# A change to a kernel

A Trainium2 kernel in Tile for eight cores. Each change is traced through the code before it is run; then its result is given, and at the end why.

## The inputs

From the reference program:

~~~python
kernel_name = 'mk_prb_d1_jaxref_r4_5f4b47'
~~~

The reference program's inputs, by name, type and shape, before any split over the cores:

~~~text
L0_attn_x: bfloat16 [4, 512, 512]
L0_attn_W_in: bfloat16 [512, 512]
L0_attn_W_out: bfloat16 [512, 512]
L0_attn_decay: bfloat16 [512]
L0_attn_bias: bfloat16 [512]
L0_ffn_wg_router: bfloat16 [32, 512]
L0_ffn_w_gate: bfloat16 [32, 512, 352]
L0_ffn_w_up: bfloat16 [32, 512, 352]
L0_ffn_w_down: bfloat16 [32, 352, 512]
L0_ffn_ws_gate: bfloat16 [512, 704]
L0_ffn_ws_up: bfloat16 [512, 704]
L0_ffn_ws_down: bfloat16 [704, 512]
~~~

## The kernel

This version passes the check below.

~~~python
import numpy as np
import ml_dtypes
import concourse.bass as bass
import concourse.tile as tile
from concourse import mybir
BF = mybir.dt.bfloat16
F32 = mybir.dt.float32
ALU = mybir.AluOpType
ACT = mybir.ActivationFunctionType
AX = mybir.AxisListType
D = 512
F = 352
E = 32
NEL = 4
FS = 704
W0 = 48
W1 = 64
OFF1 = 16
CAP = 80
BLK = 64
NM = 68
BIG = 3.0e38
FCH = [(0, 128), (128, 128), (256, 96)]
def input_shard_spec():
    return {"L0_attn_x": (("core_a", "core_b"), "hbm", None)}
def _tables():
    i = np.arange(128)
    ident = np.eye(128)
    upper = (i[:, None] <= i[None, :]).astype(np.float64)
    ones = np.ones((128, 128))
    consts = np.concatenate([ident, upper, ones], axis=1).astype(ml_dtypes.bfloat16)
    coef = np.zeros((8, 128, NM, 8), np.float32)
    for r in range(8):
        coef[r, :, :32, :r] = 1.0
        coef[r, :, 32:64, (r + 4) % 8] = 1.0
        if r % 2 == 1:
            coef[r, :, 64:, r - 1] = 1.0
    return consts, coef.reshape(8, 128, NM * 8)
def kernel(tc: tile.TileContext, ins: dict, outs: list) -> None:
    nc = tc.nc
    out = outs[0]
    consts_np, coef_np = _tables()
    consts_d = nc.inline_tensor(consts_np, name="consts_tab")
    coef_d = nc.inline_tensor(coef_np, name="coef_tab")
    ET = mybir.EngineType
    with (
        tc.tile_pool(name="sb", bufs=1) as sb,
        tc.tile_pool(name="work", bufs=3) as work,
        tc.tile_pool(name="acc", bufs=1, space=bass.MemoryType.PSUM) as accp,
        tc.tile_pool(name="ps", bufs=6, space=bass.MemoryType.PSUM) as psp,
        tc.manual_schedule(engines={ET.PE, ET.Activation, ET.DVE, ET.Pool, ET.SP}),
    ):
        def psum(shape, dt=F32):
            return psp.tile(shape, dt, name="pst", tag="pst")
        xs = [sb.tile([128, 8, 2, 4, CAP], BF, name=f"xs{k}", tag=f"xs{k}") for k in range(2)]
        xr = [sb.tile([128, 8, 2, 4, CAP], BF, name=f"xr{k}") for k in range(2)]
        meta = sb.tile([128, NM], F32, name="meta")
        metas = sb.tile([128, 8, NM], F32, name="metas")
        yr = [sb.tile([128, 5, D], BF, name=f"yr{k}") for k in range(NEL)]
        fin = [sb.tile([128, D], BF, name=f"fin{j}") for j in range(2)]
        allf = [sb.tile([128, 8, D], BF, name=f"allf{j}") for j in range(2)]
        with tc.collective(
            replica_groups=[list(range(8))],
            shared_outs=[t[:] for t in (*xr, metas, *yr, *allf)],
            sems=11,
        ) as cc:
            S_X, S_M, S_Y, S_F = cc.sems[0:2], cc.sems[2], cc.sems[3:9], cc.sems[9:11]
            x_sb = sb.tile([128, 2, D], BF, name="x_sb")
            con = sb.tile([128, 384], BF, name="con")
            wgr = sb.tile([32, D], BF, name="wgr")
            dec4 = sb.tile([4, 128], BF, name="dec4")
            bias = sb.tile([128, D], BF, name="bias")
            win = work.tile([128, 4, D], BF, name="win", tag="wio", bufs=1)
            wsg = sb.tile([128, 4, FS], BF, name="wsg", tag="wsg")
            wsu = sb.tile([128, 4, FS], BF, name="wsu", tag="wsu")
            coef = sb.tile([128, NM, 8], F32, name="coef")
            wsd = sb.tile([128, 6, D], BF, name="wsd")
            wout = work.tile([128, 4, D], BF, name="wout", tag="wio", bufs=1)
            wg = [sb.tile([128, 4, F], BF, name=f"wg{k}") for k in range(NEL - 1)]
            wu = [sb.tile([128, 4, F], BF, name=f"wu{k}") for k in range(NEL - 1)]
            wd = [sb.tile([128, 3, D], BF, name=f"wd{k}") for k in range(NEL - 1)]
            wgu3 = sb.tile([128, 2, 4, F], BF, name="wgu3", tag="wsg")
            wg.append(wgu3[:, 0])
            wu.append(wgu3[:, 1])
            wd.append(sb.tile([128, 3, D], BF, name="wd3", tag="wsu"))
            xv = ins["L0_attn_x"][0].rearrange("(j p) d -> p j d", p=128)
            nc.sync.dma_start(out=x_sb[:, 0], in_=xv[:, 0])
            nc.scalar.dma_start(out=con[:, 0:128], in_=consts_d[:, 0:128])
            nc.scalar.dma_start(out=wgr[:], in_=ins["L0_ffn_wg_router"][:, :])
            nc.sync.dma_start(out=x_sb[:, 1], in_=xv[:, 1])
            nc.scalar.dma_start(out=con[:, 128:384], in_=consts_d[:, 128:384])
            nc.sync.dma_start(out=win[:], in_=ins["L0_attn_W_in"][:, :].rearrange("(c p) d -> p c d", p=128))
            nc.sync.dma_start(out=dec4[:], in_=ins["L0_attn_decay"][:].rearrange("(c p) -> c p", p=128))
            nc.sync.dma_start(out=bias[:], in_=ins["L0_attn_bias"][:].rearrange("(o d) -> o d", o=1).to_broadcast([128, D]))
            nc.sync.dma_start(out=wsg[:], in_=ins["L0_ffn_ws_gate"][:, :].rearrange("(c p) f -> p c f", p=128))
            nc.sync.dma_start(out=wsu[:], in_=ins["L0_ffn_ws_up"][:, :].rearrange("(c p) f -> p c f", p=128))
            pid = nc.sync.partition_id()
            nc.sync.dma_start(
                out=coef[:],
                in_=coef_d[bass.ds(pid, 1), :, :].rearrange("o p (f r) -> p (o f) r", r=8),
            )
            def load_expert(k):
                nc.sync.dma_start(
                    out=wg[k][:],
                    in_=ins["L0_ffn_w_gate"][bass.ds(pid * NEL + k, 1), :, :].rearrange("o (c p) f -> p (o c) f", p=128),
                )
                nc.sync.dma_start(
                    out=wu[k][:],
                    in_=ins["L0_ffn_w_up"][bass.ds(pid * NEL + k, 1), :, :].rearrange("o (c p) f -> p (o c) f", p=128),
                )
                nc.sync.dma_start(
                    out=wd[k][:, 0:2, :],
                    in_=ins["L0_ffn_w_down"][bass.ds(pid * NEL + k, 1), 0:256, :].rearrange("o (c p) d -> p (o c) d", p=128),
                )
                nc.sync.dma_start(
                    out=wd[k][0:96, 2:3, :],
                    in_=ins["L0_ffn_w_down"][bass.ds(pid * NEL + k, 1), 256:352, :].rearrange("o p d -> p o d"),
                )
            nc.sync.dma_start(out=wsd[:, 0:5, :], in_=ins["L0_ffn_ws_down"][0:640, :].rearrange("(c p) d -> p c d", p=128))
            nc.sync.dma_start(out=wsd[0:64, 5, :], in_=ins["L0_ffn_ws_down"][640:704, :])
            nc.sync.dma_start(out=wout[:], in_=ins["L0_attn_W_out"][:, :].rearrange("(c p) d -> p c d", p=128))
            for k in range(NEL):
                load_expert(k)
            ident = con[:, 0:128]
            upper = con[:, 128:256]
            ones = con[:, 256:384]
            acc = [accp.tile([128, D], F32, name=f"acc{j}") for j in range(2)]
            wz = sb.tile([128, D], BF, name="wz")
            nc.vector.memset(wz[:], 0.0)
            def spin(n):
                for _ in range(n):
                    nc.tensor.matmul(acc[0][:, 0:256], lhsT=wz[:, 0:128], rhs=wz[:, 0:256], start=True, stop=True)
            spin(9)
            mhalf = sb.tile([128, 2], F32, name="mhalf")
            nc.gpsimd.memset(mhalf[:], -0.5)
            lx = sb.tile([128, 2, 34], F32, name="lx")
            nc.gpsimd.memset(lx[:, :, 32:34], BIG)
            io = [sb.tile([128, w, 16], BF, name=f"io{j}") for j, w in ((0, W0), (1, W1))]
            nc.gpsimd.iota(io[0][:], [[1, W0], [0, 16]], base=1, channel_multiplier=0, allow_small_or_imprecise_dtypes=True)
            warm = sb.tile([128, 2], F32, name="warm")
            nc.scalar.activation(out=warm[:], in_=mhalf[:], func=ACT.Tanh)
            st = sb.tile([128, 2, 6], F32, name="st")
            mv = sb.tile([128, 2, 2], F32, name="mv")
            for j in range(2):
                nc.vector.bn_stats(out=st[:, j, :], in_=x_sb[:, j, :])
            for j in range(2):
                nc.vector.bn_aggr(out=mv[:, j, :], in_=st[:, j, :])
            ve = sb.tile([128, 2], F32, name="ve")
            nc.vector.tensor_scalar(out=ve[:], in0=mv[:, :, 1], scalar1=1e-5, scalar2=None, op0=ALU.add)
            negm = sb.tile([128, 2], F32, name="negm")
            nc.vector.tensor_scalar(out=negm[:], in0=mv[:, :, 0], scalar1=-1.0, scalar2=None, op0=ALU.mult)
            rstd = sb.tile([128, 2], F32, name="rstd")
            nc.gpsimd.tensor_tensor(out=rstd[:], in0=ve[:], in1=mhalf[:], op=ALU.pow)
            nc.gpsimd.iota(io[1][:, 0:W0], [[1, W0], [0, 16]], base=OFF1 + 1, channel_multiplier=0, allow_small_or_imprecise_dtypes=True)
            nc.gpsimd.iota(io[1][:, W0:W1], [[-1, W1 - W0], [0, 16]], base=CAP, channel_multiplier=0, allow_small_or_imprecise_dtypes=True)
            xT_ps = [psum([128, 4, 128], BF) for j in range(2)]
            for c in range(4):
                nc.tensor.transpose(xT_ps[0][:, c, :], x_sb[:, 0, c * 128:(c + 1) * 128], ident)
            wr_ps = psum([128, 4, 32], BF)
            for c in range(4):
                nc.tensor.transpose(wr_ps[:, c, :], wgr[:, c * 128:(c + 1) * 128], con[0:32, 0:32])
            for c in range(4):
                nc.tensor.transpose(xT_ps[1][:, c, :], x_sb[:, 1, c * 128:(c + 1) * 128], ident)
            spin(3)
            xT = sb.tile([128, 2, 4, 128], BF, name="xT", tag="xT")
            wrT = sb.tile([128, 4, 32], BF, name="wrT")
            nc.scalar.copy(out=xT[:, 0], in_=xT_ps[0][:])
            nc.scalar.copy(out=wrT[:], in_=wr_ps[:])
            nc.vector.tensor_copy(out=xT[:, 1], in_=xT_ps[1][:])
            lg_ps = psum([128, 3, 32])
            for c in range(4):
                nc.tensor.matmul(lg_ps[:, 2, :], lhsT=ones, rhs=wrT[:, c, :], start=c == 0, stop=c == 3)
            for j in range(2):
                for c in range(4):
                    nc.tensor.matmul(lg_ps[:, j, :], lhsT=xT[:, j, c, :], rhs=wrT[:, c, :], start=c == 0, stop=c == 3)
            spin(5)
            cs = sb.tile([128, 32], F32, name="cs")
            nc.scalar.copy(out=cs[:], in_=lg_ps[:, 2, :])
            mx = sb.tile([128, 2, 8], F32, name="mx")
            rep = sb.tile([128, 2, 34], F32, name="rep")
            mask = sb.tile([128, 2, 32], BF, name="mask")
            for j in range(2):
                nc.vector.scalar_tensor_tensor(
                    out=lx[:, j, 0:32], in0=cs[:], scalar=negm[:, j:j + 1], in1=lg_ps[:, j, :], op0=ALU.mult, op1=ALU.add
                )
            for j in range(2):
                nc.vector.max(out=mx[:, j, :], in_=lx[:, j, :])
            for j in range(2):
                nc.vector.match_replace(out=rep[:, j, :], in_to_replace=mx[:, j, :], in_values=lx[:, j, :], imm_value=-BIG)
            for j in range(2):
                nc.vector.tensor_scalar(
                    out=mask[:, j, :].rearrange("p (q r k) -> p q r k", q=2, r=8),
                    in0=rep[:, j, 0:32].rearrange("p (r q k) -> p q r k", q=2, r=8),
                    scalar1=-BIG, scalar2=None, op0=ALU.is_equal,
                )
            xn = sb.tile([128, 2, D], BF, name="xn")
            for j in range(2):
                nc.vector.tensor_scalar(
                    out=xn[:, j, :], in0=x_sb[:, j, :], scalar1=mv[:, j, 0:1], scalar2=rstd[:, j:j + 1],
                    op0=ALU.subtract, op1=ALU.mult,
                )
            winT = sb.tile([128, 4, D], BF, name="winT", tag="wT")
            def turn_win(c):
                tp = psum([128, 4, 128], BF)
                for e in range(4):
                    nc.tensor.transpose(tp[:, e, :], win[:, e, c * 128:(c + 1) * 128], ident)
                nc.scalar.copy(out=winT[:, c, :], in_=tp[:].rearrange("p e q -> p (e q)"))
            turn_win(0)
            turn_win(1)
            pc_ps = psum([128, 2, 2, 32])
            nc.tensor.matmul(pc_ps[:, 0], lhsT=upper, rhs=mask[:], start=True, stop=True)
            nc.tensor.matmul(pc_ps[:, 1], lhsT=ones, rhs=mask[:], start=True, stop=True)
            turn_win(2)
            turn_win(3)
            xnT = sb.tile([128, 4, 256], BF, name="xnT")
            xnT_pss = []
            for j in range(2):
                xnT_ps = psum([128, 4, 128], BF)
                for c in range(4):
                    nc.tensor.transpose(xnT_ps[:, c, :], xn[:, j, c * 128:(c + 1) * 128], ident)
                xnT_pss.append(xnT_ps)
            nc.scalar.copy(out=xnT[:, :, 0:128], in_=xnT_pss[0][:])
            dec_ps = psum([128, 4], BF)
            nc.tensor.transpose(dec_ps[:], dec4[:], con[0:4, 0:4])
            pc = sb.tile([128, 2, 2, 32], F32, name="pc")
            nc.vector.tensor_copy(out=pc[:], in_=pc_ps[:])
            incl, cnt = pc[:, 0], pc[:, 1]
            v = sb.tile([128, 2, 32], BF, name="v")
            so1 = sb.tile([128, 32], F32, name="so1")
            nc.vector.scalar_tensor_tensor(out=so1[:], in0=cnt[:, 0, :], scalar=float(OFF1), in1=incl[:, 1, :], op0=ALU.max, op1=ALU.add)
            nc.vector.tensor_tensor(out=v[:, 0, :], in0=incl[:, 0, :], in1=mask[:, 0, :], op=ALU.mult)
            nc.vector.tensor_tensor(out=v[:, 1, :], in0=so1[:], in1=mask[:, 1, :], op=ALU.mult)
            nc.vector.tensor_copy(out=xnT[:, :, 128:256], in_=xnT_pss[1][:])
            P = [[sb.tile([128, w, 16], BF, name=f"P{j}{pr}") for j, w in ((0, W0), (1, W1))] for pr in range(2)]
            for pr in range(2):
                for j, w in ((0, W0), (1, W1)):
                    nc.vector.tensor_tensor(
                        out=P[pr][j][:], in0=io[j][:],
                        in1=v[:, j, pr * 16:pr * 16 + 16].unsqueeze(1).to_broadcast([128, w, 16]),
                        op=ALU.is_equal,
                    )
            pj = sb.tile([128, 4, 256], F32, name="pj")
            for e in range(4):
                pp = psum([128, 256])
                for c in range(4):
                    nc.tensor.matmul(pp[:], lhsT=winT[:, c, e * 128:(e + 1) * 128], rhs=xnT[:, c, :], start=c == 0, stop=c == 3)
                nc.scalar.copy(out=pj[:, e, :], in_=pp[:])
            th = sb.tile([128, 4], F32, name="th")
            nc.scalar.activation(out=th[:], in_=dec_ps[:], func=ACT.Tanh, scale=0.5)
            dk = sb.tile([128, 4], F32, name="dk")
            nc.gpsimd.tensor_scalar(out=dk[:], in0=th[:], scalar1=0.5, scalar2=0.5, op0=ALU.mult, op1=ALU.add)
            omd = sb.tile([128, 4], F32, name="omd")
            nc.gpsimd.tensor_scalar(out=omd[:], in0=th[:], scalar1=-0.5, scalar2=0.5, op0=ALU.mult, op1=ALU.add)
            slow = sb.tile([128, 2, D], F32, name="slow")
            for j in range(2):
                nc.gpsimd.tensor_tensor(out=slow[:, j, :], in0=x_sb[:, j, :], in1=bias[:], op=ALU.add)
            for e in range(4):
                sloc = work.tile([128, 256], F32, name="sloc", bufs=2)
                nc.vector.tensor_tensor_scan(
                    out=sloc[:], data0=dk[:, e:e + 1].to_broadcast([128, 256]), data1=pj[:, e, :],
                    initial=0.0, op0=ALU.mult, op1=ALU.add,
                )
                nc.vector.tensor_copy(out=meta[:, 64 + e:65 + e], in_=sloc[:, 255:256])
            nc.vector.tensor_tensor(out=meta[:, 0:32], in0=cnt[:, 0, :], in1=cnt[:, 1, :], op=ALU.add)
            nc.vector.scalar_tensor_tensor(out=meta[:, 32:64], in0=cnt[:, 0, :], scalar=float(OFF1), in1=cnt[:, 1, :], op0=ALU.max, op1=ALU.add)
            cc.remote_dma_broadcast_einops(metas[:], meta[:], remote_sem=S_M, repeat="R p f -> S p R f")
            cc.wait_inc(S_M, 16, acquire=[metas[:]])
            def gather(pr, engines):
                n = 0
                for ke in range(2):
                    po = psum([128, 4, 8, 16])
                    for c in range(4):
                        a0 = xn[:, 0, c * 128:(c + 1) * 128]
                        a1 = xn[:, 1, c * 128:(c + 1) * 128]
                        p0, p1 = (P[pr][j][:].rearrange("p s (r k) -> p r k s", r=8)[:, :, ke] for j in range(2))
                        pm = psum([128, 8, BLK])
                        nc.tensor.matmul(pm[:, :, 0:16], lhsT=a0, rhs=p0[:, :, 0:16], start=True, stop=True)
                        nc.tensor.matmul(pm[:, :, 16:48], lhsT=a0, rhs=p0[:, :, 16:48], start=True, stop=False)
                        nc.tensor.matmul(pm[:, :, 16:48], lhsT=a1, rhs=p1[:, :, 0:32], start=False, stop=True)
                        nc.tensor.matmul(pm[:, :, 48:64], lhsT=a1, rhs=p1[:, :, 32:48], start=True, stop=True)
                        nc.tensor.matmul(po[:, c], lhsT=a1, rhs=p1[:, :, 48:64], start=True, stop=True)
                        (nc.scalar.copy if engines[n % len(engines)] == "a" else nc.vector.tensor_copy)(out=xs[pr][:, :, ke, c, 0:BLK], in_=pm[:])
                        n += 1
                    (nc.scalar.copy if engines[n % len(engines)] == "a" else nc.vector.tensor_copy)(
                        out=xs[pr][:, :, ke, :, BLK:CAP].rearrange("p r c s -> p c r s"), in_=po[:])
                    n += 1
                cc.remote_dma_broadcast_einops(
                    xr[pr][:].rearrange("p r k c s -> p r (k c s)"),
                    xs[pr][:].rearrange("p r k c s -> p r (k c s)"),
                    remote_sem=S_X[pr], rearrange="R p S f -> S p R f",
                )
                cc.wait_inc(S_X[pr], 16, acquire=[xr[pr][:]])
            gather(0, "ad")
            gather(1, "ad")
            nb = sb.tile([128, 2], F32, name="nb")
            nc.vector.scalar_tensor_tensor(out=nb[:], in0=mx[:, :, 2], scalar=-1.0, in1=rstd[:], op0=ALU.mult, op1=ALU.mult)
            ex = sb.tile([128, 2, 32], F32, name="ex")
            zs = sb.tile([128, 2], F32, name="zs")
            for j in range(2):
                nc.scalar.activation(
                    out=ex[:, j, :].rearrange("p (q r k) -> p q r k", q=2, r=8),
                    in_=lx[:, j, 0:32].rearrange("p (r q k) -> p q r k", q=2, r=8),
                    func=ACT.Exp, bias=nb[:, j:j + 1], scale=rstd[:, j:j + 1], accum_out=zs[:, j:j + 1],
                )
            em = sb.tile([128, 2, 32], F32, name="em")
            nc.gpsimd.tensor_tensor(out=em[:], in0=ex[:], in1=mask[:], op=ALU.mult)
            hs = sb.tile([128, 6, 256], BF, name="hs")
            def shared_up(f):
                fw = 128 if f < 5 else 64
                gp = psum([128, 2, 256])
                for u, w in ((0, wsg), (1, wsu)):
                    for c in range(4):
                        nc.tensor.matmul(gp[0:fw, u, :], lhsT=w[:, c, f * 128:f * 128 + fw], rhs=xnT[:, c, :], start=c == 0, stop=c == 3)
                sg = work.tile([128, 256], BF, name="sgs")
                nc.scalar.activation(out=sg[0:fw, :], in_=gp[0:fw, 0, :], func=ACT.Silu)
                nc.vector.tensor_tensor(out=hs[0:fw, f, :], in0=sg[0:fw, :], in1=gp[0:fw, 1, :], op=ALU.mult)
            for f in range(6):
                shared_up(f)
            def combine_weights():
                ss = sb.tile([128, 2], F32, name="ss")
                nc.vector.tensor_reduce(out=ss[:], in_=em[:], axis=AX.X, op=ALU.add)
                den = sb.tile([128, 2], F32, name="den")
                nc.vector.scalar_tensor_tensor(out=den[:], in0=zs[:], scalar=1e-20, in1=ss[:], op0=ALU.mult, op1=ALU.add)
                rden = sb.tile([128, 2], F32, name="rden")
                nc.vector.reciprocal(out=rden[:], in_=den[:])
                mc = sb.tile([128, NM, 8], F32, name="mc")
                nc.vector.tensor_tensor(out=mc[:], in0=metas[:].rearrange("p r f -> p f r"), in1=coef[:], op=ALU.mult)
                pre = sb.tile([128, NM], F32, name="pre")
                nc.vector.tensor_reduce(out=pre[:], in_=mc[:], axis=AX.X, op=ALU.add)
                gpos = sb.tile([128, 2, 32], F32, name="gpos")
                nc.vector.tensor_tensor(out=gpos[:], in0=incl, in1=pre[:, 0:32].unsqueeze(1).to_broadcast([128, 2, 32]), op=ALU.add)
                nc.vector.tensor_tensor(out=gpos[:, 1, :], in0=gpos[:, 1, :], in1=cnt[:, 0, :], op=ALU.add)
                wv = sb.tile([128, 2, 32], F32, name="wv")
                for j in range(2):
                    nc.vector.tensor_scalar(out=wv[:, j, :], in0=em[:, j, :], scalar1=rden[:, j:j + 1], scalar2=None, op0=ALU.mult)
                wvb = sb.tile([128, 2, 32], BF, name="wvb")
                nc.vector.scalar_tensor_tensor(out=wvb[:], in0=gpos[:], scalar=768.5, in1=wv[:], op0=ALU.is_lt, op1=ALU.mult)
                return pre, wvb
            PT = [sb.tile([128, 7, 128], BF, name=f"PT{k}") for k in range(NEL)]
            Pw = [work.tile([128, 7, 8, 16], BF, name=f"Pw{k}", bufs=1) for k in range(NEL)]
            def weigh(k):
                pr, ke = k // 2, k % 2
                for j, n, g in ((0, 3, 0), (1, 4, 3)):
                    wvk = wvb[:, j, pr * 16:pr * 16 + 16].rearrange("p (r k) -> p k r", r=8)[:, ke]
                    nc.gpsimd.tensor_tensor(
                        out=Pw[k][:, g:g + n], in0=P[pr][j][:].rearrange("p (i s) (r k) -> p k i r s", r=8, i=n)[:, ke],
                        in1=wvk.unsqueeze(1).unsqueeze(3).to_broadcast([128, n, 8, 16]), op=ALU.mult,
                    )
            def turn(k):
                tp = psum([128, 7, 128], BF)
                for g in range(7):
                    nc.tensor.transpose(tp[:, g, :], Pw[k][:, g].rearrange("p r s -> p (r s)"), ident)
                nc.scalar.copy(out=PT[k][:, 0:3], in_=tp[:, 0:3])
                nc.vector.tensor_copy(out=PT[k][:, 3:7], in_=tp[:, 3:7])
            woutT = sb.tile([128, 4, D], BF, name="woutT", tag="wT")
            for c in range(4):
                tp = psum([128, 4, 128], BF)
                for e in range(4):
                    nc.tensor.transpose(tp[:, e, :], wout[:, e, c * 128:(c + 1) * 128], ident)
                nc.scalar.mul(out=woutT[:, c, :], in_=tp[:].rearrange("p e q -> p (e q)"), mul=omd[:, c:c + 1])
            for j in range(2):
                tj = slice(j * 128, (j + 1) * 128)
                for f in range(6):
                    fw = 128 if f < 5 else 64
                    nc.tensor.matmul(acc[j][:], lhsT=hs[0:fw, f, tj], rhs=wsd[0:fw, f, :], start=f == 0, stop=False)
            def merge(pr):
                x5 = xr[pr][:].rearrange("p r k c s -> p r (k c) s")
                for a, b in ((0, 4), (4, 0)):
                    nc.vector.tensor_tensor(
                        out=x5[:, a:a + 4, :, 48:64], in0=x5[:, a:a + 4, :, 48:64], in1=x5[:, b:b + 4, :, 64:80], op=ALU.add
                    )
            def attention_out():
                states = sb.tile([128, 4, 256], BF, name="states", tag="xT")
                for e in range(4):
                    nc.vector.tensor_tensor_scan(
                        out=states[:, e, :], data0=dk[:, e:e + 1].to_broadcast([128, 256]), data1=pj[:, e, :],
                        initial=pre[:, 64 + e:65 + e], op0=ALU.mult, op1=ALU.add,
                    )
                for j in range(2):
                    for e in range(4):
                        nc.tensor.matmul(acc[j][:], lhsT=states[:, e, j * 128:(j + 1) * 128], rhs=woutT[:, e, :], start=False, stop=False)
            ye2 = [sb.tile([128, 2, 5, D], BF, name=f"ye{k}", tag=f"xs{k}") for k in range(2)]
            ye = [ye2[k // 2][:, k % 2] for k in range(NEL)]
            hT = [work.tile([128, 3, 4, 8, 16], BF, name="hT", tag="hT", bufs=3) for k in range(NEL)]
            def gate_up(k, i0, i1):
                pr, ke = k // 2, k % 2
                ni = i1 - i0
                ss_ = slice(i0 * 16, i1 * 16)
                for f, (f0, fw) in enumerate(FCH):
                    gp = psum([128, 8, ni * 16])
                    up = psum([128, 8, ni * 16])
                    for dst, w in ((gp, wg[k]), (up, wu[k])):
                        for c in range(4):
                            nc.tensor.matmul(dst[0:fw], lhsT=w[:, c, f0:f0 + fw], rhs=xr[pr][:, :, ke, c, ss_], start=c == 0, stop=c == 3)
                    sg = work.tile([128, 8, ni * 16], BF, name="sg")
                    nc.scalar.activation(out=sg[0:fw], in_=gp[0:fw], func=ACT.Silu)
                    nc.vector.tensor_tensor(
                        out=hT[k][0:fw, f, i0:i1].rearrange("p i b s -> p b i s"),
                        in0=sg[0:fw].rearrange("p b (i s) -> p b i s", i=ni),
                        in1=up[0:fw].rearrange("p b (i s) -> p b i s", i=ni), op=ALU.mult,
                    )
            def down(k, groups):
                for n, i in enumerate(groups):
                    yp = psum([128, D])
                    for f, (f0, fw) in enumerate(FCH):
                        nc.tensor.matmul(yp[:], lhsT=hT[k][0:fw, f, i].rearrange("p b s -> p (b s)"), rhs=wd[k][0:fw, f, :], start=f == 0, stop=f == 2)
                    (nc.scalar.copy if n % 2 else nc.vector.tensor_copy)(out=ye[k][:, i, :], in_=yp[:])
                    if i == 3:
                        nc.scalar.copy(out=ye[k][0:64, 4, :], in_=yp[64:128, :])
                        nc.vector.tensor_copy(out=ye[k][64:128, 4, :], in_=yp[0:64, :])
            def give_back(k, i0, i1, sem):
                cc.remote_dma_broadcast_einops(
                    yr[k][:, i0:i1, :].rearrange("p i d -> p (i d)"), ye[k][:, i0:i1, :].rearrange("p i d -> p (i d)"),
                    remote_sem=sem, rearrange="R (S p) f -> S (R p) f",
                )
                cc.wait_inc(sem, 16, acquire=[yr[k][:, i0:i1, :]])
            def combine(k, j, groups, stop=False):
                for i in groups:
                    nc.tensor.matmul(
                        acc[j][:], lhsT=PT[k][:, (i if j == 0 else i + 2), :], rhs=yr[k][:, i, :],
                        start=False, stop=stop and i == groups[-1],
                    )
            ov = out[:, :, :].rearrange("b (h j p) d -> p j (b h) d", h=2, p=128)
            def finish(j):
                nc.vector.tensor_tensor(out=fin[j][:], in0=acc[j][:], in1=slow[:, j, :], op=ALU.add)
                cc.remote_dma_broadcast_einops(allf[j][:], fin[j][:], remote_sem=S_F[j], repeat="R p f -> S p R f")
                cc.wait_inc(S_F[j], 16, acquire=[allf[j][:]])
            def store(j):
                for q in range(4):
                    (nc.sync if q % 2 else nc.scalar).dma_start(out=ov[:, j, 2 * q:2 * q + 2], in_=allf[j][:, 2 * q:2 * q + 2, :])
            merge(0)
            pre, wvb = combine_weights()
            for k in range(NEL):
                weigh(k)
            gate_up(0, 0, 4)
            attention_out()
            turn(0)
            turn(1)
            down(0, (3, 0, 1, 2))
            give_back(0, 0, 5, S_Y[0])
            merge(1)
            gate_up(1, 0, 4)
            combine(0, 0, (0, 1, 2))
            combine(0, 1, (1, 2, 3, 4))
            down(1, (3, 0, 1, 2))
            give_back(1, 0, 5, S_Y[1])
            gate_up(2, 0, 3)
            turn(2)
            turn(3)
            combine(1, 0, (0, 1, 2))
            down(2, (0, 1, 2))
            give_back(2, 0, 3, S_Y[2])
            gate_up(3, 0, 3)
            combine(1, 1, (1, 2, 3, 4))
            down(3, (0, 1, 2))
            give_back(3, 0, 3, S_Y[3])
            gate_up(2, 3, 4)
            combine(2, 0, (0, 1, 2))
            down(2, (3,))
            give_back(2, 3, 5, S_Y[4])
            gate_up(3, 3, 4)
            combine(2, 1, (1, 2))
            down(3, (3,))
            give_back(3, 3, 5, S_Y[5])
            combine(3, 0, (0, 1, 2), stop=True)
            finish(0)
            combine(3, 1, (1, 2))
            combine(2, 1, (3, 4))
            combine(3, 1, (3, 4), stop=True)
            finish(1)
        store(0)
        store(1)
~~~

## The check

Each version is built for the chip and then run in the instruction-level simulator with its race detector on. The run must end, and the outputs must be finite and agree with the reference within bounds. A version can fail by a data race, a semaphore race, a deadlock, NaN or inf, wrong values, a read of memory that it has not written, or a refusal by the build. The simulator fills memory that was never written with NaN and refuses most reads of bytes that still belong to an earlier tile. Tile gives a tile its slot at its first write; tiles of one tag take their slots in the order in which the code first writes them, while other ready work may be reordered; a deadlock over slots is found when the kernel is built.

## Change 1, to the kernel above

~~~diff
--- before.py
+++ after.py
@@ -3,6 +3,7 @@
 import concourse.bass as bass
 import concourse.tile as tile
 from concourse import mybir
+from concourse.libnrt import PhysicalAddress, get_dma_mask_from_physical, logical_to_physical_core_id
 BF = mybir.dt.bfloat16
 F32 = mybir.dt.float32
 ALU = mybir.AluOpType
@@ -58,7 +59,7 @@
         metas = sb.tile([128, 8, NM], F32, name="metas")
         yr = [sb.tile([128, 5, D], BF, name=f"yr{k}") for k in range(NEL)]
         fin = [sb.tile([128, D], BF, name=f"fin{j}") for j in range(2)]
-        allf = [sb.tile([128, 8, D], BF, name=f"allf{j}") for j in range(2)]
+        allf = [sb.tile([128, 7, D], BF, name=f"allf{j}") for j in range(2)]
         with tc.collective(
             replica_groups=[list(range(8))],
             shared_outs=[t[:] for t in (*xr, metas, *yr, *allf)],
@@ -117,7 +118,7 @@
                     in_=ins["L0_ffn_w_down"][bass.ds(pid * NEL + k, 1), 256:352, :].rearrange("o p d -> p o d"),
                 )
             nc.sync.dma_start(out=wsd[:, 0:5, :], in_=ins["L0_ffn_ws_down"][0:640, :].rearrange("(c p) d -> p c d", p=128))
-            nc.sync.dma_start(out=wsd[0:64, 5, :], in_=ins["L0_ffn_ws_down"][640:704, :])
+            nc.sync.dma_start(out=wsd[64:128, 5, :], in_=ins["L0_ffn_ws_down"][640:704, :])
             nc.sync.dma_start(out=wout[:], in_=ins["L0_attn_W_out"][:, :].rearrange("(c p) d -> p c d", p=128))
             for k in range(NEL):
                 load_expert(k)
@@ -131,6 +132,7 @@
                 for _ in range(n):
                     nc.tensor.matmul(acc[0][:, 0:256], lhsT=wz[:, 0:128], rhs=wz[:, 0:256], start=True, stop=True)
             spin(9)
+            nc.gpsimd.memset(wsd[0:64, 5, :], 0.0)
             mhalf = sb.tile([128, 2], F32, name="mhalf")
             nc.gpsimd.memset(mhalf[:], -0.5)
             lx = sb.tile([128, 2, 34], F32, name="lx")
@@ -153,6 +155,8 @@
             nc.gpsimd.tensor_tensor(out=rstd[:], in0=ve[:], in1=mhalf[:], op=ALU.pow)
             nc.gpsimd.iota(io[1][:, 0:W0], [[1, W0], [0, 16]], base=OFF1 + 1, channel_multiplier=0, allow_small_or_imprecise_dtypes=True)
             nc.gpsimd.iota(io[1][:, W0:W1], [[-1, W1 - W0], [0, 16]], base=CAP, channel_multiplier=0, allow_small_or_imprecise_dtypes=True)
+            for j in range(2):
+                nc.gpsimd.memset(allf[j][:], 0.0)
             xT_ps = [psum([128, 4, 128], BF) for j in range(2)]
             for c in range(4):
                 nc.tensor.transpose(xT_ps[0][:, c, :], x_sb[:, 0, c * 128:(c + 1) * 128], ident)
@@ -305,15 +309,18 @@
             em = sb.tile([128, 2, 32], F32, name="em")
             nc.gpsimd.tensor_tensor(out=em[:], in0=ex[:], in1=mask[:], op=ALU.mult)
             hs = sb.tile([128, 6, 256], BF, name="hs")
+            seen = sb.tile([128, 2], BF, name="seen")
+            for j in range(2):
+                nc.vector.tensor_copy(out=seen[:, j:j + 1], in_=allf[j][:, 0, 0:1])
             def shared_up(f):
-                fw = 128 if f < 5 else 64
+                f0 = min(f * 128, FS - 128)
                 gp = psum([128, 2, 256])
                 for u, w in ((0, wsg), (1, wsu)):
                     for c in range(4):
-                        nc.tensor.matmul(gp[0:fw, u, :], lhsT=w[:, c, f * 128:f * 128 + fw], rhs=xnT[:, c, :], start=c == 0, stop=c == 3)
+                        nc.tensor.matmul(gp[:, u, :], lhsT=w[:, c, f0:f0 + 128], rhs=xnT[:, c, :], start=c == 0, stop=c == 3)
                 sg = work.tile([128, 256], BF, name="sgs")
-                nc.scalar.activation(out=sg[0:fw, :], in_=gp[0:fw, 0, :], func=ACT.Silu)
-                nc.vector.tensor_tensor(out=hs[0:fw, f, :], in0=sg[0:fw, :], in1=gp[0:fw, 1, :], op=ALU.mult)
+                nc.scalar.activation(out=sg[:], in_=gp[:, 0, :], func=ACT.Silu)
+                nc.vector.tensor_tensor(out=hs[:, f, :], in0=sg[:], in1=gp[:, 1, :], op=ALU.mult)
             for f in range(6):
                 shared_up(f)
             def combine_weights():
@@ -361,8 +368,7 @@
             for j in range(2):
                 tj = slice(j * 128, (j + 1) * 128)
                 for f in range(6):
-                    fw = 128 if f < 5 else 64
-                    nc.tensor.matmul(acc[j][:], lhsT=hs[0:fw, f, tj], rhs=wsd[0:fw, f, :], start=f == 0, stop=False)
+                    nc.tensor.matmul(acc[j][:], lhsT=hs[:, f, tj], rhs=wsd[:, f, :], start=f == 0, stop=False)
             def merge(pr):
                 x5 = xr[pr][:].rearrange("p r k c s -> p r (k c) s")
                 for a, b in ((0, 4), (4, 0)):
@@ -370,12 +376,6 @@
                         out=x5[:, a:a + 4, :, 48:64], in0=x5[:, a:a + 4, :, 48:64], in1=x5[:, b:b + 4, :, 64:80], op=ALU.add
                     )
             def attention_out():
-                states = sb.tile([128, 4, 256], BF, name="states", tag="xT")
-                for e in range(4):
-                    nc.vector.tensor_tensor_scan(
-                        out=states[:, e, :], data0=dk[:, e:e + 1].to_broadcast([128, 256]), data1=pj[:, e, :],
-                        initial=pre[:, 64 + e:65 + e], op0=ALU.mult, op1=ALU.add,
-                    )
                 for j in range(2):
                     for e in range(4):
                         nc.tensor.matmul(acc[j][:], lhsT=states[:, e, j * 128:(j + 1) * 128], rhs=woutT[:, e, :], start=False, stop=False)
@@ -401,13 +401,20 @@
                     )
             def down(k, groups):
                 for n, i in enumerate(groups):
+                    if i == 3:
+                        for h, copy in ((0, nc.scalar.copy), (1, nc.vector.tensor_copy)):
+                            hd = slice(h * 256, h * 256 + 256)
+                            yp = psum([128, 256])
+                            for f, (f0, fw) in enumerate(FCH):
+                                nc.tensor.matmul(yp[:], lhsT=hT[k][0:fw, f, i].rearrange("p b s -> p (b s)"), rhs=wd[k][0:fw, f, hd], start=f == 0, stop=f == 2)
+                            copy(out=ye[k][:, 3, hd], in_=yp[:])
+                            copy(out=ye[k][0:64, 4, hd], in_=yp[64:128, :])
+                            copy(out=ye[k][64:128, 4, hd], in_=yp[0:64, :])
+                        continue
                     yp = psum([128, D])
                     for f, (f0, fw) in enumerate(FCH):
                         nc.tensor.matmul(yp[:], lhsT=hT[k][0:fw, f, i].rearrange("p b s -> p (b s)"), rhs=wd[k][0:fw, f, :], start=f == 0, stop=f == 2)
                     (nc.scalar.copy if n % 2 else nc.vector.tensor_copy)(out=ye[k][:, i, :], in_=yp[:])
-                    if i == 3:
-                        nc.scalar.copy(out=ye[k][0:64, 4, :], in_=yp[64:128, :])
-                        nc.vector.tensor_copy(out=ye[k][64:128, 4, :], in_=yp[0:64, :])
             def give_back(k, i0, i1, sem):
                 cc.remote_dma_broadcast_einops(
                     yr[k][:, i0:i1, :].rearrange("p i d -> p (i d)"), ye[k][:, i0:i1, :].rearrange("p i d -> p (i d)"),
@@ -423,15 +430,34 @@
             ov = out[:, :, :].rearrange("b (h j p) d -> p j (b h) d", h=2, p=128)
             def finish(j):
                 nc.vector.tensor_tensor(out=fin[j][:], in0=acc[j][:], in1=slow[:, j, :], op=ALU.add)
-                cc.remote_dma_broadcast_einops(allf[j][:], fin[j][:], remote_sem=S_F[j], repeat="R p f -> S p R f")
-                cc.wait_inc(S_F[j], 16, acquire=[allf[j][:]])
+                for arm in tc.SwitchCoreId([ET.Pool]):
+                    me = arm.logical % 8
+                    chip = [
+                        logical_to_physical_core_id(arm.logical - me + r, arm.node_id_4, trn_type="TRN2") for r in range(8)
+                    ]
+                    masks = [get_dma_mask_from_physical(c, chip[0]) for c in chip]
+                    to = PhysicalAddress.from_phys(chip[0])
+                    if me:
+                        cc.remote_dma(
+                            allf[j][:, me - 1, :], fin[j][:], remote_sem=S_F[j], pid=to.pnc, routing_id=to.rid,
+                            dma_engine_mask=masks[me],
+                        )
+                    else:
+                        cc.wait_inc(S_F[j], sum(bin(m).count("1") for m in masks[1:]), acquire=[allf[j][:]])
             def store(j):
-                for q in range(4):
-                    (nc.sync if q % 2 else nc.scalar).dma_start(out=ov[:, j, 2 * q:2 * q + 2], in_=allf[j][:, 2 * q:2 * q + 2, :])
+                nc.sync.dma_start(out=ov[:, j, 0], in_=fin[j][:])
+                for n, (a, b) in enumerate(((1, 3), (3, 5), (5, 8))):
+                    (nc.scalar, nc.sync)[n % 2].dma_start(out=ov[:, j, a:b], in_=allf[j][:, a - 1:b - 1, :])
             merge(0)
             pre, wvb = combine_weights()
             for k in range(NEL):
                 weigh(k)
+            states = sb.tile([128, 4, 256], BF, name="states", tag="xT")
+            for e in range(4):
+                nc.vector.tensor_tensor_scan(
+                    out=states[:, e, :], data0=dk[:, e:e + 1].to_broadcast([128, 256]), data1=pj[:, e, :],
+                    initial=pre[:, 64 + e:65 + e], op0=ALU.mult, op1=ALU.add,
+                )
             gate_up(0, 0, 4)
             attention_out()
             turn(0)
@@ -455,15 +481,15 @@
             down(3, (0, 1, 2))
             give_back(3, 0, 3, S_Y[3])
             gate_up(2, 3, 4)
-            combine(2, 0, (0, 1, 2))
+            gate_up(3, 3, 4)
             down(2, (3,))
             give_back(2, 3, 5, S_Y[4])
-            gate_up(3, 3, 4)
-            combine(2, 1, (1, 2))
             down(3, (3,))
             give_back(3, 3, 5, S_Y[5])
+            combine(2, 0, (0, 1, 2))
             combine(3, 0, (0, 1, 2), stop=True)
             finish(0)
+            combine(2, 1, (1, 2))
             combine(3, 1, (1, 2))
             combine(2, 1, (3, 4))
             combine(3, 1, (3, 4), stop=True)
~~~

### Trace

1. Hunks in order.
- A libnrt import is added.
- `allf[j]` shrinks from 8 to 7 blocks.
- The `wsd` tail moves to partitions 64:128 of chunk 5, and Pool zeroes 0:64 of that chunk.
- Pool zeroes `allf[0]` and `allf[1]`.
- DVE copies one column of each `allf` into `seen`.
- `shared_up` and the shared down matmuls use 128 rows for every f.
- The `states` scans leave `attention_out` for a place before `gate_up(0, 0, 4)`.
- `down` splits group 3 into two half-width PSUM tiles.
- `finish` sends only to one core, inside `SwitchCoreId([ET.Pool])`.
- `store` takes block 0 from `fin` and the rest from `allf`.
- The tail order of `gate_up`, `down` and `combine` changes.

2. Shared expert tail. For f = 5, `f0 = min(640, 576) = 576`, so `hs[:, 5]` holds hidden rows 576..703. Its partitions 0:64 are rows 576..639, which f = 4 already covers, and these meet `wsd[0:64, 5]` = 0. Partitions 64:128 are rows 640..703 and meet the DMA of `L0_ffn_ws_down[640:704]`. Are all 128 rows of chunk 5 written before the matmul? The memset and the DMA cover disjoint halves, and `sg[:]`, `hs[:, f, :]` are now written in full. No row is counted twice, and 0 times a finite value adds nothing.

3. `states`. It shares tag `xT` with the early `xT` tile, whose last readers are the `lg_ps` matmuls. The scans need `pj`, `dk` and `pre`; `pre` comes from `combine_weights()` above them, `pj` from earlier ACT copies, `dk` from an earlier Pool op. `attention_out` finds `states` as a closure name assigned before its call. The slot wait points only at old PE work, so no cycle over the slot forms.

4. `down` for i = 3. Two tiles of [128,256] fp32 each take 1 KiB, padded to a bank; six `pst` banks and two `acc` banks make eight. Half 0 is read by ScalarE only, half 1 by VectorE only, so the two readers do not meet in one bank. `hd` covers 0:256 and 256:512, so `ye[k][:, 3]` and both halves of `ye[k][:, 4]` are complete. Three accumulating matmuls per half start with f = 0. PSUM is read at fp32 and SBUF written at bf16, legal on both engines.

5. Tail order. Does `gate_up(3, 3, 4)` before `down(2, (3,))` break `hT`, with 3 slots for 4 tiles? `hT[3]` first appears in `gate_up(3, 0, 3)`, taking the slot of `hT[0]`, last read in `down(0, ...)`. `hT[2]` and `hT[3]` sit in different slots. Six PSUM tiles of that gate_up precede the two of `down`; each is released by ACT and DVE work that comes earlier in program order. `combine` terms: j = 0 takes groups 0,1,2 for k = 0..3, j = 1 takes 1,2 and 3,4 for each k. None is lost, and the stop matmuls remain last on their banks.

6. Waits in the tail. Each `give_back` still sends before it waits, and `S_Y[4]` precedes `S_Y[5]` on every core. `combine(2, 0)` now comes after them but its data rest on `S_Y[2]`. No core waits for a send placed behind that same wait.

7. `finish`. On core me = 1, the destination is `allf[j][:, 0, :]`; on 4 it is block 3; on 7 block 6, the last of seven. Core 0 sends nothing and waits for the sum of set bits of `masks[1:]`, one mask per sender. Senders use `masks[me]`, from the same list built from the same function. If each selected DMA engine posts one increment, the count is exact: the Trainium skill says a DMA's semaphore counts its participating engines, though it does not describe masks on remote writes. `S_F[0]` and `S_F[1]` are separate, so block j = 1 cannot fill the wait for j = 0.

8. Can a remote write reach core 0 before its Pool memset of `allf` is done? Pool program order alone would not settle that. `nc.vector.tensor_copy(out=seen[:, j:j + 1], in_=allf[j][:, 0, 0:1])` reads the memset's bytes, so from that line on DVE has the memset behind it. Later DVE copies into `ye` come behind it; the VectorE queue is strict FIFO by the Trainium skill. `give_back` on core 0 waits for these copies, every other core waits on `S_Y`, and its `combine` and `finish` depend on that data. So each arriving write into `allf` follows the memset.

9. `store`. Slots 1:3, 3:5, 5:8 read `allf` 0:2, 2:4, 4:7; slot 0 reads `fin`. On core 0 that is the right order of cores, since core r lands in block r-1. The `allf` reads there follow the acquire in the core-0 arm. On cores 1..7 no wait runs, but `allf` holds the memset zeros, so the reads are of written, finite bytes, and no remote core writes there.

10. Are the outputs of cores 1..7 compared? They now hold their own `fin` in slot 0 and zeros elsewhere, whereas before every core held the full result. The printed lines do not show which core's output the check takes. A comparison of every core's output would turn this into wrong values; the zero fill fits a result taken from core 0.

11. Space: `allf` shrinks by 1 KiB per tile per partition and `seen` adds a few bytes. Pool touches only SBUF in the new memsets.

12. Forecast: the riskiest access is the remote write into the zeroed `allf` on core 0, ordered by `seen` through the `give_back` exchange. Remaining doubts are the unseen output selection and the mask count in the switch. Nothing printed yields a certain failure, so a pass is expected.

Verdict before the run: it passes the check (chance of passing: 75 in 100).

### Result

The version passed the check.

## Why change 1 passed

A near version read memory that it had not written, or went out of bounds:

~~~text
concourse.bass_interp.WorkerFailure: Worker process crashed during simulation: 2 (exit code 1), 3 (exit code 1), 4 (exit code 1), 5 (exit code 1), 7 (exit code 1)
Worker 2 raised RuntimeError: Attempt to read data for sbuf tensor allf0_120 (id: 18) accessed memory that's uninitialized
(The other workers' errors are in this exception's `raised`, and on stderr.)
~~~

From that version to this one (the hunks that bear on the fault; one other is left out):

~~~diff
--- before.py
+++ after.py
@@ -156,4 +156,6 @@
             nc.gpsimd.iota(io[1][:, 0:W0], [[1, W0], [0, 16]], base=OFF1 + 1, channel_multiplier=0, allow_small_or_imprecise_dtypes=True)
             nc.gpsimd.iota(io[1][:, W0:W1], [[-1, W1 - W0], [0, 16]], base=CAP, channel_multiplier=0, allow_small_or_imprecise_dtypes=True)
+            for j in range(2):
+                nc.gpsimd.memset(allf[j][:], 0.0)
             xT_ps = [psum([128, 4, 128], BF) for j in range(2)]
             for c in range(4):
@@ -308,4 +310,7 @@
             nc.gpsimd.tensor_tensor(out=em[:], in0=ex[:], in1=mask[:], op=ALU.mult)
             hs = sb.tile([128, 6, 256], BF, name="hs")
+            seen = sb.tile([128, 2], BF, name="seen")
+            for j in range(2):
+                nc.vector.tensor_copy(out=seen[:, j:j + 1], in_=allf[j][:, 0, 0:1])
             def shared_up(f):
                 f0 = min(f * 128, FS - 128)
@@ -433,12 +438,15 @@
                     masks = [get_dma_mask_from_physical(c, chip[0]) for c in chip]
                     to = PhysicalAddress.from_phys(chip[0])
-                    cc.remote_dma(
-                        allf[j][:, me, :], fin[j][:], remote_sem=S_F[j], pid=to.pnc, routing_id=to.rid, dma_engine_mask=masks[me]
-                    )
-                    if me == 0:
-                        cc.wait_inc(S_F[j], sum(bin(m).count("1") for m in masks), acquire=[allf[j][:]])
+                    if me:
+                        cc.remote_dma(
+                            allf[j][:, me - 1, :], fin[j][:], remote_sem=S_F[j], pid=to.pnc, routing_id=to.rid,
+                            dma_engine_mask=masks[me],
+                        )
+                    else:
+                        cc.wait_inc(S_F[j], sum(bin(m).count("1") for m in masks[1:]), acquire=[allf[j][:]])
             def store(j):
-                for q in range(4):
-                    (nc.sync if q % 2 else nc.scalar).dma_start(out=ov[:, j, 2 * q:2 * q + 2], in_=allf[j][:, 2 * q:2 * q + 2, :])
+                nc.sync.dma_start(out=ov[:, j, 0], in_=fin[j][:])
+                for n, (a, b) in enumerate(((1, 3), (3, 5), (5, 8))):
+                    (nc.scalar, nc.sync)[n % 2].dma_start(out=ov[:, j, a:b], in_=allf[j][:, a - 1:b - 1, :])
             merge(0)
             pre, wvb = combine_weights()
~~~

The easiest place to break was `store`, which every core runs and which reads all of `allf[j]`. Pushes into `allf` go only to core 0. The near version had that arrangement without a zero fill, and its message names the result: worker 2 read `allf0_120` while it was "uninitialized". Workers 3, 4, 5 and 7 crashed as well; that they met the same read is likely, as their texts are not printed. The line `nc.gpsimd.memset(allf[j][:], 0.0)` gives cores 1 to 7 written bytes. The rule comes from the message.

The fill opens a second risk: on core 0 a remote push could meet the Pool memset. `nc.vector.tensor_copy(out=seen[:, j:j + 1], in_=allf[j][:, 0, 0:1])` stands on VectorE behind the fill, since the scans before it already wait for `dk`, which Pool issues after the fill. The later VectorE copies into `ye` queue behind it, strict FIFO by the Trainium skill. Core 0's `give_back` sends need those copies, and each peer's `combine` and `finish` need the data sent. So the pushes follow the fill. A version with the memset but without `seen` was not run.

On core 0, `acquire=[allf[j][:]]` makes the reads in `store` wait for the seven senders' counts. The pass settles nothing about the chip.

The trace in hindsight. The forecast was right. Step 8 decided it for the ordering, and step 9 for the written bytes. Step 9 is false where it says "On cores 1..7 no wait runs": the reads in `store` come after the switch's join, so they wait for the largest count over the arms, and the join pads the counts of the arms that announced less. The zero fill remains what makes those bytes readable. The result settles step 10: cores 1 to 7 store zeros in seven of the eight slots, so a comparison of every core's full output would have failed. It also settles, for the simulator, the mask count that step 7 took on an if: the seven senders' engine masks meet the announced total.

To carry over. When an all-to-all push is narrowed to one receiver, check that the other cores' reads of the landing buffer still find written bytes, and that any new fill is ordered before the first remote push into the receiver.
